# A change to a kernel

A Trainium2 kernel in Tile for eight cores. Each change is traced through the code before it is run; then its result is given, and at the end why.

## The inputs

From the reference program:

~~~python
kernel_name = 'mk_adaln_d1_jaxref_r8_e8062f'
~~~

The reference program's inputs, by name, type and shape, before any split over the cores:

~~~text
L0_attn_src: bfloat16 [4, 1024, 128]
L0_attn_ln1_g: bfloat16 [128]
L0_attn_ln1_b: bfloat16 [128]
L0_attn_ln2_g: bfloat16 [128]
L0_attn_ln2_b: bfloat16 [128]
L0_attn_W1: bfloat16 [128, 512]
L0_attn_b1: bfloat16 [512]
L0_attn_W2: bfloat16 [512, 128]
L0_attn_b2: bfloat16 [128]
L0_ffn_gate_w: bfloat16 [8, 128]
L0_ffn_w1: bfloat16 [8, 512, 128]
L0_ffn_b1: bfloat16 [8, 512]
L0_ffn_w2: bfloat16 [8, 128, 512]
L0_ffn_b2: bfloat16 [8, 128]
L0_ffn_sw1: bfloat16 [512, 128]
L0_ffn_sb1: bfloat16 [512]
L0_ffn_sw2: bfloat16 [128, 512]
L0_ffn_sb2: bfloat16 [128]
L0_c: bfloat16 [4, 128]
L0_wmod: bfloat16 [128, 768]
~~~

## The kernel

This version passes the check below.

~~~python
import numpy as np
import ml_dtypes
from concourse import bass, mybir
from concourse.libnrt import (
    PhysicalAddress,
    get_dma_mask_from_physical,
    logical_to_physical_core_id,
)
BF = mybir.dt.bfloat16
F32 = mybir.dt.float32
I32 = mybir.dt.int32
ACT = mybir.ActivationFunctionType
OP = mybir.AluOpType
AX = mybir.AxisListType
ET = mybir.EngineType
def input_shard_spec():
    return {
        "L0_attn_src": (("core_a", "core_b"), None, None),
        "L0_c": (("core_a", "core_b"), None),
    }
def _consts():
    ident = np.eye(128, dtype=np.float32)
    a = np.arange(128)[:, None]
    b = np.arange(64)[None, :]
    band = ((b <= a) & (a <= b + 64)).astype(np.float32)
    perm = np.zeros((2, 128, 128), np.float32)
    nsum = np.zeros((2, 128, 128), np.float32)
    for t in range(2):
        for gg in range(2):
            for r in range(32):
                perm[t, 32 * (2 * t + gg) + r, 64 * gg + r] = 1.0
            for i in range(4):
                head = 4 * (2 * t + gg) + i
                nsum[t, 8 * head : 8 * head + 8, 64 * gg + 32 + i] = -1.0
    mean = np.eye(128, dtype=np.float32)
    mean[127, :] = -1.0
    mean[:, 127] = 0.0
    wide = np.concatenate([ident, band, -1.0e30 * (1.0 - band), perm[0], perm[1], nsum[0], nsum[1], mean], axis=1)
    r = np.arange(128)
    cols = np.zeros((128, 12), np.float32)
    for gg in range(2):
        for i in range(4):
            q = r - 64 * gg
            cols[:, 4 * gg + i] = ((q >= 8 * i) & (q < 8 * i + 8)) | (q == 32 + i)
    q = r % 64
    cols[:, 8] = q < 32
    cols[:, 9] = (q >= 32) & (q < 36)
    cols[:, 10] = r < 127
    cols[:, 11] = r == 127
    par = np.zeros((2, 128, 10), np.float32)
    for h in range(2):
        t = 64 * np.arange(8)[None, :] + np.arange(128)[:, None]
        ok = (t >= 32) & (t < 544)
        if h == 1:
            ok |= t < 32
        else:
            ok |= t >= 544
        par[h, :, :8] = ok
        par[h, :, 8] = h
        par[h, :, 9] = 1 - h
    wide = np.concatenate([wide.astype(ml_dtypes.bfloat16), cols.view(ml_dtypes.bfloat16)], axis=1)
    return wide, par.reshape(256, 10)
def kernel(tc, ins, outs):
    nc = tc.nc
    V, S, G, T, Y = nc.vector, nc.scalar, nc.gpsimd, nc.tensor, nc.sync
    out = outs[0]
    wide_np, par_np = _consts()
    wide_d = nc.inline_tensor(wide_np, name="k_wide")
    par_d = nc.inline_tensor(par_np, name="k_par")
    x = ins["L0_attn_src"].rearrange("b s d -> (b s) d")
    pid = V.partition_id()
    hb = pid % 2
    with (
        tc.sbuf_pool(name="sb", bufs=1) as sb,
        tc.psum_pool(name="ps", bufs=1) as ps,
    ):
        BUFS = {"big": 2, "hd": 2, "o": 1, "y": 1, "tp0": 1, "tp1": 1}
        def bank(shape, tag, dt=F32):
            return ps.tile(shape, dt, name="ps_" + tag, tag=tag, bufs=BUFS[tag])
        def tp_tile(h, shape):
            return bank(shape, "tp%d" % h, BF)
        xm = sb.tile([128, 4, 128], BF, name="xm")
        xnh = sb.tile([128, 128], BF, name="xnh")
        ones = sb.tile([128, 128], BF, name="ones")
        xa = sb.tile([128, 8, 128], BF, name="xa")
        xh = sb.tile([64, 128], BF, name="xh")
        par2 = sb.tile([128, 2, 10], F32, name="par2")
        par = sb.tile([128, 10], F32, name="par")
        wide = sb.tile([128, 920], BF, name="wide")
        kc = sb.tile([128, 10], F32, name="kc")
        onec = sb.tile([128, 1], BF, name="onec")
        SEL = sb.tile([128, 2, 2, 128], BF, name="SEL")
        ccol = sb.tile([128, 1], BF, name="ccol")
        wmod = sb.tile([128, 768], BF, name="wmod")
        rst = sb.tile([128, 128], BF, name="rst")
        bz = sb.tile([128, 9, 512], BF, name="bz")
        zero = sb.tile([128, 512], BF, name="zero")
        b2a = sb.tile([128, 128], BF, name="b2a")
        b2r = sb.tile([128, 128], BF, name="b2r")
        g2b = sb.tile([128, 2, 128], BF, name="g2b")
        W1 = sb.tile([128, 512], BF, name="W1")
        W2 = sb.tile([128, 4, 128], BF, name="W2")
        w1T = sb.tile([128, 9, 512], BF, name="w1T")
        w2T = sb.tile([128, 4, 9, 128], BF, name="w2T")
        every = sb.tile([128, 7, 2, 2, 128], BF, name="every")
        G.memset(kc[:, 0:1], float(np.exp(-1.0)))
        G.memset(kc[:, 1:2], 1e-5)
        G.memset(kc[:, 2:4], -0.5)
        for k, v in enumerate((1.0, 0.0, 1.0, 0.0, 1.44, 0.09)):
            G.memset(kc[:, 4 + k : 5 + k], v)
        G.memset(onec[:], 1.0)
        G.memset(xnh[:], 0.0)
        for t_ in (b2a, b2r, rst):
            G.memset(t_[:], 0.0)
        V.memset(bz[:], 0.0)
        G.memset(zero[:], 0.0)
        G.memset(ones[:], 1.0)
        G.memset(SEL[:], 0.0)
        S.preload_act_table_set("natural_log_exp_and_others")
        def row(name):
            return ins[name].rearrange("(a d) -> a d", a=1)
        Y.dma_start(out=xa[:], in_=x.rearrange("(i p) d -> p i d", p=128))
        Y.dma_start(out=xh[:], in_=x[480:544, :])
        Y.dma_start(out=par2[:], in_=par_d.rearrange("(h p) n -> p h n", h=2))
        S.dma_start(out=ccol[:], in_=ins["L0_c"].rearrange("a (p o) -> p (a o)", o=1))
        S.dma_start(out=wmod[:], in_=ins["L0_wmod"][:, :])
        S.dma_start(out=wide[:], in_=wide_d[:, :])
        def load_w1(lo, hi):
            src = ins["L0_ffn_sw1"][:, :] if lo == 8 else ins["L0_ffn_w1"][lo:hi].rearrange("e f d -> (e f) d")
            Y.dma_start_transpose(out=w1T[:, lo:hi, :].rearrange("p e f -> p (e f)").unsqueeze(1), in_=src)
        def load_w2(lo, hi):
            src = ins["L0_ffn_sw2"][:, :] if lo == 8 else ins["L0_ffn_w2"][lo:hi].rearrange("e d f -> (e d) f")
            Y.dma_start_transpose(out=w2T[:, :, lo:hi, :].rearrange("p c e d -> p c (e d)"), in_=src)
        load_w1(8, 9)
        load_w1(0, 2)
        Y.dma_start(out=bz[127:128, 8, :], in_=row("L0_ffn_sb1"))
        Y.dma_start(out=bz[127:128, 0:8, :], in_=ins["L0_ffn_b1"].rearrange("(a e) f -> a e f", a=1))
        load_w2(8, 9)
        Y.dma_start(out=g2b[:, 0, :], in_=ins["L0_attn_ln2_g"][:].partition_broadcast(128))
        Y.dma_start(out=g2b[:, 1, :], in_=ins["L0_attn_ln2_b"][:].partition_broadcast(128))
        Y.dma_start(out=b2a[0:8, :], in_=ins["L0_ffn_b2"][:, :])
        Y.dma_start(out=b2a[8:9, :], in_=row("L0_ffn_sb2"))
        Y.dma_start(out=b2r[0:1, :], in_=row("L0_attn_b2"))
        Y.dma_start(out=rst[0:1, :], in_=row("L0_attn_ln1_g"))
        Y.dma_start(out=rst[1:2, :], in_=row("L0_attn_ln1_b"))
        Y.dma_start(out=rst[2:10, :], in_=ins["L0_ffn_gate_w"][:, :])
        Y.dma_start(out=rst[10:14, :], in_=ins["L0_attn_b1"].rearrange("(c p) -> c p", p=128))
        Y.dma_start(out=W1[:], in_=ins["L0_attn_W1"][:, :])
        Y.dma_start(out=W2[:], in_=ins["L0_attn_W2"].rearrange("(c p) d -> p c d", p=128))
        load_w2(0, 2)
        load_w1(2, 8)
        load_w2(2, 8)
        cols = wide[:, 896:920].bitcast(F32)
        mean = wide[:, 768:896]
        ident = wide[:, 0:128]
        band = wide[:, 128:192]
        negb = wide[:, 192:256]
        perm = [wide[:, 256:384], wide[:, 384:512]]
        nsum = [wide[:, 512:640], wide[:, 640:768]]
        def rstd(out_, var):
            S.activation(out=out_, in_=var, func=ACT.Ln, bias=kc[0 : out_.shape[0], 1:2])
            S.activation(out=out_, in_=out_, func=ACT.Exp, scale=-0.5)
        def stats(mv, src, name):
            p = src.shape[0]
            st = sb.tile([128, 6], F32, name=name)
            V.bn_stats(out=st[0:p, :], in_=src)
            V.bn_aggr(out=mv, in_=st[0:p, :])
        th = sb.tile([128, 1], F32, name="th")
        sil = sb.tile([128, 3], BF, name="sil")
        mv1 = sb.tile([128, 5, 2], F32, name="mv1")
        rs1 = sb.tile([128, 5], F32, name="rs1")
        nm1 = sb.tile([128, 5], F32, name="nm1")
        st1 = sb.tile([128, 5, 6], F32, name="st1")
        xn = sb.tile([128, 4, 128], BF, name="xn")
        cs = sb.tile([128, 4], F32, name="cs")
        halo = sb.tile([128, 2, 2], F32, name="halo")
        lim = sb.tile([128, 2], F32, name="lim")
        okb = sb.tile([128, 2], BF, name="okb")
        oki = sb.tile([1, 1], I32, name="oki")
        hT = [sb.tile([128, 320], BF, name="hT%d" % h) for h in range(2)]
        sq = [sb.tile([128, 256], BF, name="sq%d" % h) for h in range(2)]
        rows = sb.tile([128, 2, 128], F32, name="rows")
        arow = sb.tile([128, 2, 128], F32, name="arow")
        G.tensor_tensor(out=th[:], in0=kc[:, 0:1], in1=ccol[:], op=OP.pow)
        def warm(n, w=512, tag="hd"):
            wp = bank([128, 512], tag)
            for _ in range(n):
                T.matmul(wp[:, 0:w], lhsT=zero[:, 0:128], rhs=zero[:, 0:w], start=True, stop=True)
        with tc.manual_schedule(engines={ET.DVE, ET.Activation, ET.PE}):
            V.memset(mv1[:, 4, :], 1.0)
            V.tensor_copy(out=xm[:], in_=xa[:, bass.ds(hb * 4, 4), :])
            V.bn_stats(out=st1[:, 0, :], in_=xm[:, 0, :])
            V.bn_stats(out=st1[:, 1, :], in_=xm[:, 1, :])
            V.tensor_scalar(out=th[:], in0=th[:], scalar1=1.0, scalar2=None, op0=OP.add)
            V.bn_stats(out=st1[0:64, 4, :], in_=xh[:])
            V.reciprocal(out=th[:], in_=th[:])
            V.bn_stats(out=st1[:, 2, :], in_=xm[:, 2, :])
            V.tensor_tensor(out=sil[:, 0:1], in0=ccol[:], in1=th[:], op=OP.mult)
            V.tensor_tensor(out=th[:], in0=ccol[:], in1=th[:], op=OP.mult)
            V.bn_stats(out=st1[:, 3, :], in_=xm[:, 3, :])
            V.tensor_tensor(out=th[:], in0=th[:], in1=sil[:, 0:1], op=OP.subtract)
            V.bn_aggr(out=mv1[:, 0, :], in_=st1[:, 0, :])
            V.bn_aggr(out=mv1[:, 1, :], in_=st1[:, 1, :])
            V.tensor_copy(out=sil[:, 1:2], in_=th[:])
            V.bn_aggr(out=mv1[0:64, 4, :], in_=st1[0:64, 4, :])
            V.bn_aggr(out=mv1[:, 2, :], in_=st1[:, 2, :])
            V.tensor_tensor(out=sil[:, 2:3], in0=th[:], in1=sil[:, 1:2], op=OP.subtract)
            V.bn_aggr(out=mv1[:, 3, :], in_=st1[:, 3, :])
            rstd(rs1[:], mv1[:, :, 1])
            modp = bank([128, 4], "o")
            for k, src in enumerate((1, 0, 4, 3)):
                for q in range(3):
                    T.matmul(modp[:, k : k + 1], lhsT=wmod[:, 128 * src : 128 * src + 128], rhs=sil[:, q : q + 1], start=(q == 0), stop=(q == 2))
            V.tensor_copy(out=par[:], in_=par2[:, bass.ds(hb, 1), :].rearrange("p a n -> p (a n)"))
            V.scalar_tensor_tensor(out=nm1[:], in0=mv1[:, :, 0], scalar=-1.0, in1=rs1[:], op0=OP.mult, op1=OP.mult)
            V.tensor_scalar(out=xn[:, 0, :], in0=xm[:, 0, :], scalar1=mv1[:, 0, 0:1], scalar2=rs1[:, 0:1], op0=OP.subtract, op1=OP.mult)
            V.tensor_scalar(out=xn[:, 1, :], in0=xm[:, 1, :], scalar1=mv1[:, 1, 0:1], scalar2=rs1[:, 1:2], op0=OP.subtract, op1=OP.mult)
            for i in (2, 3):
                S.activation(out=xn[:, i, :], in_=xm[:, i, :], func=ACT.Identity, scale=rs1[:, i : i + 1], bias=nm1[:, i : i + 1])
            V.tensor_tensor(out=cs[:], in0=modp[:], in1=kc[:, 4:8], op=OP.add)
            V.tensor_tensor(out=lim[:], in0=cs[:, 0:2], in1=cs[:, 0:2], op=OP.mult)
            V.tensor_scalar(out=halo[:, 0, :], in0=cs[:, 0:2], scalar1=par[:, 8:9], scalar2=None, op0=OP.mult)
            V.tensor_tensor(out=okb[:], in0=lim[:], in1=kc[:, 8:10], op=OP.is_le)
            V.tensor_scalar(out=xnh[0:64, :], in0=xh[:], scalar1=mv1[0:64, 4, 0:1], scalar2=rs1[0:64, 4:5], op0=OP.subtract, op1=OP.mult)
            Mx = sb.tile([128, 128], BF, name="Mx")
            G.tensor_scalar(out=Mx[:], in0=mean, scalar1=cs[:, 2:3], scalar2=None, op0=OP.mult)
            G.tensor_copy(out=Mx[:, 127:128], in_=cs[:, 3:4])
            okp = bank([128, 1], "y")
            tp = tp_tile(0, [128, 640])
            tph = tp[:, 512:640]
            for i in range(2):
                T.transpose(tp[:, 128 * i : 128 * i + 128], xn[:, i, :], ident)
            T.matmul(okp[:], lhsT=okb[:, 0:1].to_broadcast([128, 128]), rhs=onec[:], start=True, stop=False)
            T.matmul(okp[:], lhsT=okb[:, 1:2].to_broadcast([128, 128]), rhs=onec[:], start=False, stop=True)
            T.transpose(tp[:, 256:384], xn[:, 2, :], ident)
            T.transpose(tph, xnh[:], ident)
            T.transpose(tp[:, 384:512], xn[:, 3, :], ident)
            warm(2)
            tphs = tph[:, bass.ds(32 - hb * 32, 32)]
            V.tensor_copy(out=oki[:], in_=okp[0:1, :])
            V.tensor_scalar(out=hT[0][:, 32:320], in0=tp[:, 0:288], scalar1=cs[:, 0:1], scalar2=cs[:, 1:2], op0=OP.mult, op1=OP.add)
            V.tensor_scalar(out=hT[0][:, 0:32], in0=tphs, scalar1=halo[:, 0, 0:1], scalar2=halo[:, 0, 1:2], op0=OP.mult, op1=OP.add)
            V.tensor_scalar(out=halo[:, 1, :], in0=cs[:, 0:2], scalar1=par[:, 9:10], scalar2=None, op0=OP.mult)
            V.tensor_tensor(out=sq[0][:], in0=hT[0][:, 32:288], in1=hT[0][:, 32:288], op=OP.mult)
            S.activation(out=sq[1][:], in_=tp[:, 256:512], func=ACT.Square, scale=cs[:, 0:1], bias=cs[:, 1:2])
            S.activation(out=hT[1][:, 0:288], in_=tp[:, 224:512], func=ACT.Identity, scale=cs[:, 0:1], bias=cs[:, 1:2])
            okr = nc.values_load(oki[0:1, 0:1], engines=[ET.PE, ET.DVE, ET.Pool], min_val=0, max_val=256)
            ops0 = [bank([128, 320], "big") for _ in range(2)]
            for t in range(2):
                T.matmul(ops0[t][:], lhsT=perm[t], rhs=hT[0][:], start=True, stop=False)
            warm(1, 256)
        def fold(e, tag):
            wp = bank([128, 512], tag)
            T.matmul(wp[:], lhsT=Mx[:], rhs=w1T[:, e, :], start=True, stop=True)
            return wp
        def fold2(e, tag):
            wp = bank([128, 512], tag)
            T.matmul(wp[:], lhsT=ident, rhs=bz[:, e, :], start=True, stop=False)
            T.matmul(wp[:], lhsT=Mx[:], rhs=w1T[:, e, :], start=False, stop=True)
            return wp
        def folded2(e, wp):
            S.copy(out=w1T[:, e, :], in_=wp[:])
        def folded(e, wp):
            V.tensor_tensor(out=w1T[:, e, :], in0=wp[:], in1=bz[:, e, :], op=OP.add)
        with tc.If(okr < 256):
            V.tensor_scalar(out=hT[1][:, 288:320], in0=tphs, scalar1=halo[:, 1, 0:1], scalar2=halo[:, 1, 1:2], op0=OP.mult, op1=OP.add)
            hm = sb.tile([128, 16], F32, name="hm")
            V.tensor_reduce(out=hm[:], in_=ident.rearrange("p (h d) -> p h d", d=8), axis=AX.X, op=OP.add)
            neg = sb.tile([128, 192], F32, name="neg")
            G.memset(neg[:], 0.0)
            G.affine_select(out=neg[:], in_=neg[:], pattern=[[1, 192]], compare_op=OP.is_ge, fill=-3.0e38, base=0, channel_multiplier=-1)
            G.affine_select(out=neg[:], in_=neg[:], pattern=[[-1, 192]], compare_op=OP.is_ge, fill=-3.0e38, base=64, channel_multiplier=1)
            for h in range(2):
                for i in range(2):
                    mx = sb.tile([128, 16], F32, name="mx", tag="mx", bufs=2)
                    for hd in range(16):
                        hq = sb.tile([128, 128], BF, name="hq", tag="hq", bufs=2)
                        V.tensor_scalar(out=hq[:], in0=hT[h][:, 32 + 128 * i : 160 + 128 * i], scalar1=hm[:, hd : hd + 1], scalar2=None, op0=OP.mult)
                        sc = bank([128, 192], "hd")
                        T.matmul(sc[:], lhsT=hq[:], rhs=hT[h][:, 128 * i : 128 * i + 192], start=True, stop=True)
                        sm = sb.tile([128, 192], F32, name="sm", tag="sm", bufs=2)
                        V.tensor_tensor(out=sm[:], in0=sc[:], in1=neg[:], op=OP.add)
                        V.tensor_reduce(out=mx[:, hd : hd + 1], in_=sm[:], axis=AX.X, op=OP.max)
                    mf = sb.tile([128, 16, 8], BF, name="mf", tag="mf", bufs=2)
                    V.memset(mf[:], 0.0)
                    V.tensor_copy(out=mf[:, :, 0], in_=mx[:])
                    mt = tp_tile(1, [128, 128])
                    T.transpose(mt[:], mf[:].rearrange("p h d -> p (h d)"), ident)
                    V.tensor_copy(out=sq[h][:, 128 * i : 128 * i + 128], in_=mt[:])
        mv2 = [sb.tile([128, 2, 2], F32, name="mv2%d" % h) for h in range(2)]
        KA = [sb.tile([128, 2, 320], BF, name="KA%d" % h) for h in range(2)]
        QR = [sb.tile([128, 2, 256], BF, name="QR%d" % h) for h in range(2)]
        QX = [sb.tile([128, 2, 8, 256], BF, name="QX%d" % h) for h in range(2)]
        VW = [sb.tile([128, 4, 16, 9], BF, name="VW%d" % h) for h in range(2)]
        def keys(h, t, src):
            S.activation(out=KA[h][:, t, :], in_=src[:], func=ACT.Identity, scale=cols[:, 8:9], bias=cols[:, 9:10])
        def expand(h, i):
            if h == 0 and i == 7:
                S.activation(out=QX[h][:, :, i, :], in_=QR[h][:], func=ACT.Identity, scale=cols[:, i : i + 1])
            else:
                V.tensor_scalar(out=QX[h][:, :, i, :], in0=QR[h][:], scalar1=cols[:, i : i + 1], scalar2=None, op0=OP.mult)
        def values_t(h):
            tpv = tp_tile(1 - h, [128, 4, 128])
            for j in range(4):
                T.transpose(tpv[:, j, :], hT[h][:, 64 * j : 64 * j + 128], ident)
            return tpv
        def values(h, tpv):
            V.tensor_copy(out=VW[h][:, :, :, 0:8], in_=tpv[:].rearrange("p j (h d) -> p j h d", d=8))
            G.tensor_copy(out=VW[h][:, :, :, 8], in_=par[:, 4 * h : 4 * h + 4].unsqueeze(2).to_broadcast([128, 4, 16]))
        def score(h, u):
            j, t = divmod(u, 2)
            big = bank([128, 8, 64], "hd" if (h, u) in ((0, 3), (0, 5), (0, 7), (1, 2)) else "big")
            pe_mask = True
            T.matmul(big[:], lhsT=KA[h][:, t, 64 * j : 64 * j + 128], rhs=QX[h][:, t, :, 64 * j : 64 * j + 64], start=True, stop=not pe_mask)
            P2 = sb.tile([128, 8, 64], BF, name="P2", tag="P2", bufs=6)
            if pe_mask:
                T.matmul(big[:], lhsT=ident, rhs=negb.unsqueeze(1).to_broadcast([128, 8, 64]), start=False, stop=True)
                S.activation(out=P2[:], in_=big[:], func=ACT.Exp)
            else:
                P = sb.tile([128, 8, 64], BF, name="P", tag="P", bufs=3)
                S.activation(out=P[:], in_=big[:], func=ACT.Exp)
                V.tensor_tensor(out=P2[:], in0=P[:], in1=band.unsqueeze(1).to_broadcast([128, 8, 64]), op=OP.mult)
            return P2
        def weigh(h, u, P2, oT):
            j, t = divmod(u, 2)
            for i in range(4):
                pr = 4 * t + i
                T.matmul(
                    oT[:, j % 2, pr, :],
                    lhsT=P2[:, 2 * i : 2 * i + 2, :].rearrange("p a q -> p (a q)"),
                    rhs=VW[h][:, j, 2 * pr : 2 * pr + 2, :].rearrange("p a d -> p (a d)"),
                    start=True, stop=True,
                )
        def normalise(h, ti, oT):
            n = normal(h, ti, oT)
            next(n)
            return next(n)
        def normal(h, ti, oT):
            rden = sb.tile([128, 2, 8, 2], F32, name="rden%d%d" % (h, ti))
            att = sb.tile([128, 2, 8, 2, 8], BF, name="att%d%d" % (h, ti))
            o5 = oT[:].rearrange("p w a (b d) -> p w a b d", d=9)
            V.reciprocal(out=rden[:], in_=o5[:, :, :, :, 8])
            yield
            for w in range(2):
                V.tensor_tensor(out=att[:, w], in0=o5[:, w, :, :, 0:8], in1=rden[:, w].unsqueeze(3).to_broadcast([128, 8, 2, 8]), op=OP.mult)
            yield att
        def merge(h, ti, att, y1):
            T.matmul(y1[:, ti, :], lhsT=hT[h][:, 32 + 128 * ti : 160 + 128 * ti], rhs=ident, start=True, stop=False)
            for hp in range(2):
                dst = y1[:, ti, :].rearrange("p (a b d) -> p a b d", b=2, d=8)[:, :, hp, :]
                for w in range(2):
                    T.matmul(dst, lhsT=SEL[:, w, hp, :], rhs=att[:, w, :, hp, :], start=False, stop=(w == 1 and hp == 1))
            if h == 0:
                stats(mv2[h][:, ti, :], y1[:, ti, :], "st2%d%d" % (h, ti))
        def rstd2(out_, mv, name):
            if name.endswith("0"):
                return rstd(out_, mv[:, :, 1])
            ve = sb.tile([128, 2], F32, name=name)
            G.tensor_scalar(out=ve[:], in0=mv[:, :, 1], scalar1=1e-5, scalar2=None, op0=OP.add)
            G.tensor_tensor(out=out_, in0=ve[:], in1=kc[:, 2:4], op=OP.pow)
        acc = [sb.tile([128, 2, 128], F32, name="acc%d" % h) for h in range(2)]
        xT = [sb.tile([128, 256], BF, name="xT%d" % h) for h in range(2)]
        h4T = [sb.tile([128, 256], BF, name="h4T%d" % h) for h in range(2)]
        def chain(h, y1):
            rs2 = sb.tile([128, 2], F32, name="rs2%d" % h)
            rstd2(rs2[:], mv2[h], "ve2%d" % h)
            xn2 = sb.tile([128, 2, 128], BF, name="xn2%d" % h)
            yield
            tp2 = tp_tile(1, [128, 2, 128])
            for i in range(2):
                V.tensor_scalar(out=xn2[:, i, :], in0=y1[:, i, :], scalar1=mv2[h][:, i, 0:1], scalar2=rs2[:, i : i + 1], op0=OP.subtract, op1=OP.mult)
            yield
            for i in range(2):
                T.transpose(tp2[:, i, :], xn2[:, i, :], ident)
            x1T = sb.tile([128, 256], BF, name="x1T%d" % h)
            yield
            V.tensor_scalar(out=x1T[:], in0=tp2[:].rearrange("p i n -> p (i n)"), scalar1=RT[:, 0:1], scalar2=RT[:, 1:2], op0=OP.mult, op1=OP.add)
            f1 = sb.tile([128, 4, 256], BF, name="f1%d" % h)
            yield
            fb = [bank([128, 2, 256], ("hd", "tp1")[c2]) for c2 in range(2)]
            for c in (2, 0, 3, 1):
                T.matmul(fb[c // 2][:, c % 2, :], lhsT=W1[:, 128 * c : 128 * c + 128], rhs=x1T[:], start=True, stop=True)
            yield
            for c in (2, 3):
                S.activation(out=f1[:, c, :], in_=fb[1][:, c % 2, :], func=ACT.Relu, bias=BT[:, c : c + 1])
            for c in (0, 1):
                V.tensor_scalar(out=f1[:, c, :], in0=fb[0][:, c, :], scalar1=BT[:, c : c + 1], scalar2=0.0, op0=OP.add, op1=OP.max)
            yield
            y2 = bank([128, 2, 128], "hd")
            mv3 = sb.tile([128, 2, 2], F32, name="mv3%d" % h)
            st3 = sb.tile([128, 2, 6], F32, name="st3%d" % h)
            rs3 = sb.tile([128, 2], F32, name="rs3%d" % h)
            T.matmul(y2[:], lhsT=ones[:], rhs=b2r[:].unsqueeze(1).to_broadcast([128, 2, 128]), start=True, stop=False)
            for i in range(2):
                T.matmul(y2[:, i, :], lhsT=x1T[:, 128 * i : 128 * i + 128], rhs=ident, start=False, stop=False)
                for c in range(4):
                    T.matmul(y2[:, i, :], lhsT=f1[:, c, 128 * i : 128 * i + 128], rhs=W2[:, c, :], start=False, stop=(i == 1 and c == 3))
            yield
            for i in range(2):
                V.bn_stats(out=st3[:, i, :], in_=y2[:, i, :])
            for i in range(2):
                V.bn_aggr(out=mv3[:, i, :], in_=st3[:, i, :])
            rstd2(rs3[:], mv3, "ve3%d" % h)
            yn = sb.tile([128, 2, 128], F32, name="yn%d" % h)
            mv4 = sb.tile([128, 2, 2], F32, name="mv4%d" % h)
            st4 = sb.tile([128, 2, 6], F32, name="st4%d" % h)
            rs4 = sb.tile([128, 2], F32, name="rs4%d" % h)
            yield
            for i in range(2):
                V.scalar_tensor_tensor(out=yn[:, i, :], in0=y2[:, i, :], scalar=mv3[:, i, 0:1], in1=Grow[:], op0=OP.subtract, op1=OP.mult)
            yield
            for i in range(2):
                V.scalar_tensor_tensor(out=acc[h][:, i, :], in0=yn[:, i, :], scalar=rs3[:, i : i + 1], in1=xB[:, 2 * h + i, :], op0=OP.mult, op1=OP.add)
            for i in range(2):
                V.bn_stats(out=st4[:, i, :], in_=acc[h][:, i, :])
            for i in range(2):
                V.bn_aggr(out=mv4[:, i, :], in_=st4[:, i, :])
            rstd2(rs4[:], mv4, "ve4%d" % h)
            xn4 = sb.tile([128, 2, 128], BF, name="xn4%d" % h)
            yield
            tp4 = tp_tile(1, [128, 2, 128])
            for i in range(2):
                V.tensor_scalar(out=xn4[:, i, :], in0=acc[h][:, i, :], scalar1=mv4[:, i, 0:1], scalar2=rs4[:, i : i + 1], op0=OP.subtract, op1=OP.mult)
            yield
            for i in range(2):
                T.transpose(tp4[:, i, :], xn4[:, i, :], ident)
            yield
            V.tensor_scalar(out=xT[h][:], in0=tp4[:].rearrange("p i n -> p (i n)"), scalar1=cols[:, 10:11], scalar2=cols[:, 11:12], op0=OP.mult, op1=OP.add)
            V.tensor_scalar(out=h4T[h][:], in0=tp4[:].rearrange("p i n -> p (i n)"), scalar1=cs[:, 2:3], scalar2=cs[:, 3:4], op0=OP.mult, op1=OP.add)
        WE = [sb.tile([128, 2, 9], F32, name="we%d" % h) for h in range(2)]
        WET = [sb.tile([128, 2, 128], BF, name="weT%d" % h) for h in range(2)]
        WEB = [sb.tile([128, 2, 128], BF, name="web%d" % h) for h in range(2)]
        for h in range(2):
            G.memset(WEB[h][:], 0.0)
        def gate(h):
            we, weT = WE[h], WET[h]
            gp = bank([128, 2, 8], "tp0")
            for i in range(2):
                T.matmul(gp[:, i, :], lhsT=h4T[h][:, 128 * i : 128 * i + 128], rhs=gwT[:], start=True, stop=True)
            lg = sb.tile([128, 2, 8], F32, name="lg%d" % h)
            m8 = sb.tile([128, 2, 8], F32, name="m8%d" % h)
            ex = sb.tile([128, 2, 8], F32, name="ex%d" % h)
            en = sb.tile([128, 2, 8], F32, name="en%d" % h)
            den = sb.tile([128, 2], F32, name="den%d" % h)
            lr = sb.tile([128, 2, 8], F32, name="lr%d" % h)
            web = WEB[h]
            yield
            V.tensor_copy(out=lg[:], in_=gp[:])
            for i in range(2):
                V.max(out=m8[:, i, :], in_=lg[:, i, :])
            yield
            V.tensor_tensor(out=ex[:], in0=lg[:], in1=m8[:, :, 0:1].to_broadcast([128, 2, 8]), op=OP.subtract)
            S.activation(out=ex[:], in_=ex[:], func=ACT.Tanh, scale=0.5)
            V.memset(m8[:, :, 2:8], 3.0e38)
            for i in range(2):
                V.match_replace(out=lr[:, i, :], in_to_replace=m8[:, i, :], in_values=lg[:, i, :], imm_value=-3.0e38)
            yield
            V.memset(we[:, :, 8:9], 1.0)
            V.tensor_tensor(out=lr[:], in0=lr[:], in1=lg[:], op=OP.not_equal)
            yield
            V.tensor_scalar(out=en[:], in0=ex[:], scalar1=-1.0, scalar2=1.0, op0=OP.mult, op1=OP.add)
            yield
            V.reciprocal(out=en[:], in_=en[:])
            yield
            V.scalar_tensor_tensor(out=ex[:], in0=ex[:], scalar=1.0, in1=en[:], op0=OP.add, op1=OP.mult)
            yield
            V.tensor_reduce(out=den[:], in_=ex[:], axis=AX.X, op=OP.add)
            yield
            V.reciprocal(out=den[:], in_=den[:])
            yield
            V.tensor_tensor(out=ex[:], in0=ex[:], in1=den[:].unsqueeze(2).to_broadcast([128, 2, 8]), op=OP.mult)
            yield
            V.tensor_tensor(out=we[:, :, 0:8], in0=ex[:], in1=lr[:], op=OP.mult)
            V.tensor_copy(out=web[:, :, 0:9], in_=we[:])
            yield
            tpw = tp_tile(0, [128, 2, 128])
            for i in range(2):
                T.transpose(tpw[:, i, :], web[:, i, :], ident)
            yield
            V.tensor_copy(out=weT[:], in_=tpw[:])
        fin = [sb.tile([128, 2, 128], BF, name="fin%d" % h) for h in range(2)]
        order = [0, 1, 2, 8, 3, 4, 5, 6, 7]
        hids, counts = {}, {"y": 0, "h": 0}
        def hidden(h, e, part):
            if h == 0:
                if part == 0:
                    hids[h, e] = sb.tile([128, 4, 256], BF, name="hid", tag="hid", bufs=4)
                hid = hids[h, e]
                hd = bank([128, 2, 256], "big")
                for u in range(2):
                    c = 2 * part + u
                    T.matmul(hd[:, u, :], lhsT=w1T[:, e, 128 * c : 128 * c + 128], rhs=xT[0][:], start=True, stop=True)
                S.activation(out=hid[:, 2 * part : 2 * part + 2, :], in_=hd[:], func=ACT.Gelu)
            else:
                hid = hids[h, e, part] = sb.tile([128, 4, 128], BF, name="hidb", tag="hidb", bufs=8)
                hd = bank([128, 4, 128], ("big", "hd")[counts["h"] // 2 % 2])
                counts["h"] += 1
                for c in range(4):
                    T.matmul(hd[:, c, :], lhsT=w1T[:, e, 128 * c : 128 * c + 128], rhs=xT[1][:, 128 * part : 128 * part + 128], start=True, stop=True)
                S.activation(out=hid[:], in_=hd[:], func=ACT.Gelu)
        yps = {}
        odd = sb.tile([128, 2, 128], F32, name="odd")
        YB = dict(zip(order, ("o", "y", "o", "y", "hd", "o", "y", "tp1", "o")))
        def project(h, e, i):
            if h == 0:
                if i == 0:
                    yps[e] = bank([128, 2, 128], YB[e])
                dst, hid = yps[e][:, i, :], hids[h, e][:, :, 128 * i : 128 * i + 128]
            else:
                yb = bank([128, 128], ("y", "tp1", "o", "tp0")[counts["y"] % 4])
                counts["y"] += 1
                dst, hid = yb[:], hids[h, e, i][:]
            for c in range(4):
                T.matmul(dst, lhsT=hid[:, c, :], rhs=w2T[:, c, e, :], start=(c == 0), stop=(c == 3 and e != 8))
            if e == 8:
                T.matmul(dst, lhsT=WET[h][:, i, :], rhs=b2a[:], start=False, stop=True)
            k = order.index(e)
            w, a = WE[h][:, i, e : e + 1], acc[h][:, i, :]
            def add():
                if h == 0 or (k not in (1, 3) or (i == 1 and k == 3)):
                    V.scalar_tensor_tensor(out=(fin if k == 8 else acc)[h][:, i, :], in0=dst, scalar=w, in1=a, op0=OP.mult, op1=OP.add)
                elif k == 1:
                    V.tensor_scalar(out=odd[:, i, :], in0=dst, scalar1=w, scalar2=None, op0=OP.mult)
                else:
                    V.scalar_tensor_tensor(out=odd[:, i, :], in0=dst, scalar=w, in1=odd[:, i, :], op0=OP.mult, op1=OP.add)
                if h == 1 and k == (4, 2)[i]:
                    V.tensor_tensor(out=a, in0=a, in1=odd[:, i, :], op=OP.add)
            return add
        def y1_tile():
            return bank([128, 2, 128], "hd")
        with tc.manual_schedule(engines={ET.DVE, ET.Activation, ET.PE}):
            for t in range(2):
                T.matmul(ops0[t][:, 32:288], lhsT=nsum[t], rhs=sq[0][:], start=False, stop=True)
            for t in range(2):
                S.copy(out=QR[0][:, t, :], in_=ops0[t][:, 32:288])
            tpvA = values_t(0)
            rowp = bank([128, 2, 128], "y")
            for k, src in enumerate((2, 5)):
                for q in range(3):
                    T.matmul(rowp[:, k, :], lhsT=sil[:, q : q + 1].to_broadcast([128, 128]), rhs=wmod[:, 128 * src : 128 * src + 128], start=(q == 0), stop=(q == 2))
            for t in range(2):
                keys(0, t, ops0[t])
            for i in range(8):
                expand(0, i)
            S.copy(out=rows[:], in_=rowp[:])
            S.activation(out=arow[:], in_=rowp[:], func=ACT.Abs)
            g1 = sb.tile([128, 2, 128], F32, name="g1")
            gbr = sb.tile([128, 128], BF, name="gbr")
            G.tensor_scalar(out=arow[:], in0=arow[:], scalar1=0.25, scalar2=None, op0=OP.max)
            G.tensor_scalar(out=g1[:], in0=rows[:], scalar1=0.0, scalar2=2.0, op0=OP.is_ge, op1=OP.mult)
            G.tensor_scalar(out=g1[:], in0=g1[:], scalar1=-1.0, scalar2=None, op0=OP.add)
            G.tensor_tensor(out=g1[:], in0=g1[:], in1=arow[:], op=OP.mult)
            G.tensor_copy(out=gbr[:], in_=g1[:, 1, :])
            for w in range(2):
                for hp in range(2):
                    G.tensor_copy(out=SEL[64 * hp : 64 * hp + 64, w, hp, 64 * w : 64 * w + 64], in_=wide[64 * hp : 64 * hp + 64, 64 * hp : 64 * hp + 64])
            Grow = sb.tile([128, 128], BF, name="Grow")
            Brow = sb.tile([128, 128], F32, name="Brow")
            G.tensor_tensor(out=Grow[:], in0=g1[:, 0, :], in1=g2b[:, 0, :], op=OP.mult)
            G.tensor_tensor(out=Brow[:], in0=g1[:, 0, :], in1=g2b[:, 1, :], op=OP.mult)
            xB = sb.tile([128, 4, 128], F32, name="xB")
            G.tensor_tensor(out=xB[:], in0=xm[:], in1=Brow[:].unsqueeze(1).to_broadcast([128, 4, 128]), op=OP.add)
            G.tensor_tensor(out=b2a[:], in0=b2a[:], in1=g1[:, 1, :], op=OP.mult)
            for e in (8, 0, 1, 2, 3, 4, 5, 6, 7):
                G.tensor_tensor(out=w2T[:, :, e, :], in0=w2T[:, :, e, :], in1=gbr[:].unsqueeze(1).to_broadcast([128, 4, 128]), op=OP.mult)
            values(0, tpvA)
            w8 = fold(8, "hd")
            w0 = fold(0, "hd")
            p, q = {}, {}
            p[0] = score(0, 0)
            V.tensor_scalar(out=hT[1][:, 288:320], in0=tphs, scalar1=halo[:, 1, 0:1], scalar2=halo[:, 1, 1:2], op0=OP.mult, op1=OP.add)
            p[1] = score(0, 1)
            ops1 = []
            for t in range(2):
                ops1.append(bank([128, 320], ("tp0", "y")[t]))
                T.matmul(ops1[t][:], lhsT=perm[t], rhs=hT[1][:], start=True, stop=False)
                T.matmul(ops1[t][:, 32:288], lhsT=nsum[t], rhs=sq[1][:], start=False, stop=True)
                V.tensor_copy(out=QR[1][:, t, :], in_=ops1[t][:, 32:288])
            folded(8, w8)
            folded(0, w0)
            p[2] = score(0, 2)
            oT0 = bank([128, 2, 8, 18], "o")
            weigh(0, 0, p[0], oT0)
            keys(1, 0, ops1[0])
            p[3] = score(0, 3)
            weigh(0, 1, p[1], oT0)
            tpb = tp_tile(1, [128, 128])
            T.transpose(tpb[:], rst[:], ident)
            RT = sb.tile([128, 2], F32, name="RT")
            BT = sb.tile([128, 4], F32, name="BT")
            gwT = sb.tile([128, 8], BF, name="gwT")
            for i in range(4):
                expand(1, i)
            p[4] = score(0, 4)
            weigh(0, 2, p[2], oT0)
            tpvB = values_t(1)
            keys(1, 1, ops1[1])
            p[5] = score(0, 5)
            weigh(0, 3, p[3], oT0)
            for i in range(4, 8):
                expand(1, i)
            V.tensor_copy(out=RT[:], in_=tpb[:, 0:2])
            V.tensor_copy(out=gwT[:], in_=tpb[:, 2:10])
            V.tensor_copy(out=BT[:], in_=tpb[:, 10:14])
            att0 = normalise(0, 0, oT0)
            p[6] = score(0, 6)
            oT1 = bank([128, 2, 8, 18], "y")
            weigh(0, 4, p[4], oT1)
            p[7] = score(0, 7)
            weigh(0, 5, p[5], oT1)
            y1A = y1_tile()
            merge(0, 0, att0, y1A)
            w1 = fold(1, "tp1")
            weigh(0, 6, p[6], oT1)
            weigh(0, 7, p[7], oT1)
            q[0] = score(1, 0)
            q[1] = score(1, 1)
            q[2] = score(1, 2)
            att1 = normalise(0, 1, oT1)
            values(1, tpvB)
            folded(1, w1)
            merge(0, 1, att1, y1A)
            w5 = fold2(5, "tp1")
            rs2 = sb.tile([128, 2], F32, name="rs20")
            rstd(rs2[:], mv2[0][:, :, 1])
            folded2(5, w5)
            w2 = fold(2, "hd")
            q[3] = score(1, 3)
            xn2 = sb.tile([128, 2, 128], BF, name="xn20")
            tp2 = tp_tile(0, [128, 2, 128])
            for i in range(2):
                V.tensor_scalar(out=xn2[:, i, :], in0=y1A[:, i, :], scalar1=mv2[0][:, i, 0:1], scalar2=rs2[:, i : i + 1], op0=OP.subtract, op1=OP.mult)
            for i in range(2):
                T.transpose(tp2[:, i, :], xn2[:, i, :], ident)
            x1T = sb.tile([128, 256], BF, name="x1T0")
            V.tensor_scalar(out=x1T[:], in0=tp2[:].rearrange("p i n -> p (i n)"), scalar1=RT[:, 0:1], scalar2=RT[:, 1:2], op0=OP.mult, op1=OP.add)
            q[4] = score(1, 4)
            oT = bank([128, 2, 8, 18], "o")
            for u in range(4):
                weigh(1, u, q[u], oT)
            f1 = sb.tile([128, 4, 256], BF, name="f10")
            fb = [bank([128, 2, 256], ("y", "tp1")[c2]) for c2 in range(2)]
            for c in (2, 0, 3, 1):
                T.matmul(fb[c // 2][:, c % 2, :], lhsT=W1[:, 128 * c : 128 * c + 128], rhs=x1T[:], start=True, stop=True)
            folded(2, w2)
            w6 = fold2(6, "hd")
            for c in (2, 3):
                S.activation(out=f1[:, c, :], in_=fb[1][:, c % 2, :], func=ACT.Relu, bias=BT[:, c : c + 1])
            for c in (0, 1):
                V.tensor_scalar(out=f1[:, c, :], in0=fb[0][:, c, :], scalar1=BT[:, c : c + 1], scalar2=0.0, op0=OP.add, op1=OP.max)
            att0 = normalise(1, 0, oT)
            folded2(6, w6)
            y2 = bank([128, 2, 128], "tp0")
            T.matmul(y2[:], lhsT=ones[:], rhs=b2r[:].unsqueeze(1).to_broadcast([128, 2, 128]), start=True, stop=False)
            for i in range(2):
                T.matmul(y2[:, i, :], lhsT=x1T[:, 128 * i : 128 * i + 128], rhs=ident, start=False, stop=False)
            mv3 = sb.tile([128, 2, 2], F32, name="mv30")
            rs3 = sb.tile([128, 2], F32, name="rs30")
            for i in range(2):
                for c in (0, 2, 1, 3):
                    T.matmul(y2[:, i, :], lhsT=f1[:, c, 128 * i : 128 * i + 128], rhs=W2[:, c, :], start=False, stop=(i == 1 and c == 3))
            q[5] = score(1, 5)
            w3 = fold2(3, "tp1")
            st3 = sb.tile([128, 2, 6], F32, name="st30")
            for i in range(2):
                V.bn_stats(out=st3[:, i, :], in_=y2[:, i, :])
            for i in range(2):
                V.bn_aggr(out=mv3[:, i, :], in_=st3[:, i, :])
            rstd(rs3[:], mv3[:, :, 1])
            folded2(3, w3)
            q[6] = score(1, 6)
            oT = bank([128, 2, 8, 18], "o")
            weigh(1, 4, q[4], oT)
            q[7] = score(1, 7)
            weigh(1, 5, q[5], oT)
            w7 = fold2(7, "y")
            yn = sb.tile([128, 2, 128], F32, name="yn0")
            mv4 = sb.tile([128, 2, 2], F32, name="mv40")
            st4 = sb.tile([128, 2, 6], F32, name="st40")
            rs4 = sb.tile([128, 2], F32, name="rs40")
            for i in range(2):
                V.scalar_tensor_tensor(out=yn[:, i, :], in0=y2[:, i, :], scalar=mv3[:, i, 0:1], in1=Grow[:], op0=OP.subtract, op1=OP.mult)
            for i in range(2):
                V.scalar_tensor_tensor(out=acc[0][:, i, :], in0=yn[:, i, :], scalar=rs3[:, i : i + 1], in1=xB[:, i, :], op0=OP.mult, op1=OP.add)
            for i in range(2):
                V.bn_stats(out=st4[:, i, :], in_=acc[0][:, i, :])
            for i in range(2):
                V.bn_aggr(out=mv4[:, i, :], in_=st4[:, i, :])
            rstd(rs4[:], mv4[:, :, 1])
            folded2(7, w7)
            dum = sb.tile([128, 2], F32, name="dum")
            S.activation(out=dum[:], in_=rs4[:], func=ACT.Gelu)
            weigh(1, 6, q[6], oT)
            weigh(1, 7, q[7], oT)
            y1B = y1_tile()
            merge(1, 0, att0, y1B)
            w4 = fold2(4, "tp1")
            folded2(4, w4)
            warm(2)
            nb = normal(1, 1, oT)
            next(nb)
            xn4 = sb.tile([128, 2, 128], BF, name="xn40")
            tp4 = tp_tile(0, [128, 2, 128])
            for i in range(2):
                V.tensor_scalar(out=xn4[:, i, :], in0=acc[0][:, i, :], scalar1=mv4[:, i, 0:1], scalar2=rs4[:, i : i + 1], op0=OP.subtract, op1=OP.mult)
                T.transpose(tp4[:, i, :], xn4[:, i, :], ident)
            att1 = next(nb)
            st2 = sb.tile([128, 2, 6], F32, name="st21")
            V.bn_stats(out=st2[:, 0, :], in_=y1B[:, 0, :])
            merge(1, 1, att1, y1B)
            V.tensor_scalar(out=xT[0][:], in0=tp4[:].rearrange("p i n -> p (i n)"), scalar1=cols[:, 10:11], scalar2=cols[:, 11:12], op0=OP.mult, op1=OP.add)
            V.tensor_scalar(out=h4T[0][:], in0=tp4[:].rearrange("p i n -> p (i n)"), scalar1=cs[:, 2:3], scalar2=cs[:, 3:4], op0=OP.mult, op1=OP.add)
            acts = []
            def accumulate(n):
                for _ in range(n):
                    acts.pop(0)()
            ga_, cb_ = gate(0), chain(1, y1B)
            units = [(e, i) for i in range(2) for e in order]
            def step(g):
                next(g, None)
            def h(k, part):
                hidden(0, order[k], part)
            def p(k, part):
                acts.append(project(0, order[k], part))
            def hb(*ks):
                for k in ks:
                    hidden(1, *units[k])
            h(0, 0)
            h(0, 1)
            V.bn_stats(out=st2[:, 1, :], in_=y1B[:, 1, :])
            for i in range(2):
                V.bn_aggr(out=mv2[1][:, i, :], in_=st2[:, i, :])
            step(cb_)
            step(ga_)
            step(ga_)
            h(1, 0)
            step(ga_)
            step(ga_)
            h(1, 1)
            step(cb_)
            step(ga_)
            step(ga_)
            p(0, 0)
            step(ga_)
            h(2, 0)
            step(cb_)
            p(0, 1)
            step(ga_)
            h(2, 1)
            step(cb_)
            step(ga_)
            p(1, 0)
            step(ga_)
            h(3, 0)
            step(cb_)
            step(ga_)
            step(cb_)
            step(ga_)
            p(1, 1)
            h(3, 1)
            step(ga_)
            step(cb_)
            accumulate(2)
            step(ga_)
            h(4, 0)
            step(cb_)
            accumulate(2)
            p(2, 0)
            h(4, 1)
            p(2, 1)
            step(cb_)
            h(5, 0)
            p(3, 0)
            accumulate(2)
            h(5, 1)
            p(3, 1)
            step(cb_)
            h(6, 0)
            accumulate(2)
            p(4, 0)
            h(6, 1)
            p(4, 1)
            h(7, 0)
            step(cb_)
            p(5, 0)
            accumulate(2)
            h(7, 1)
            p(5, 1)
            h(8, 0)
            step(cb_)
            step(cb_)
            h(8, 1)
            p(6, 0)
            gb_ = gate(1)
            hb(0)
            step(gb_)
            accumulate(2)
            p(6, 1)
            step(gb_)
            hb(1)
            step(gb_)
            p(7, 0)
            accumulate(1)
            step(gb_)
            p(7, 1)
            accumulate(1)
            step(gb_)
            step(gb_)
            hb(2)
            step(gb_)
            accumulate(1)
            step(gb_)
            hb(3)
            p(8, 0)
            step(gb_)
            accumulate(1)
            p(8, 1)
            step(gb_)
            hb(4)
            step(gb_)
            hb(5)
            acts.append(project(1, *units[0]))
            hb(6)
            acts.append(project(1, *units[1]))
            step(gb_)
            accumulate(2)
            step(gb_)
            done = 2
            for k in range(7, len(units) + 1):
                if k < len(units):
                    hb(k)
                for _ in range(2 if k - done > 2 else 1):
                    while len(acts) > 1:
                        acts.pop(0)()
                    acts.append(project(1, *units[done]))
                    done += 1
            while done < len(units):
                acts.append(project(1, *units[done]))
                acts.pop(0)()
                done += 1
            for f in acts:
                f()
        def dest(lo, hi, h, i):
            return out.rearrange("b (r h i p) d -> p (b r) h i d", r=2, h=2, p=128)[:, lo:hi, h, i, :]
        for h in range(2):
            for i in range(2):
                S.dma_start(out=dest(0, 1, h, i), in_=fin[h][:, i : i + 1, :])
        G.tensor_copy(out=every[0:1, 0, 0, 0, 0:2], in_=h4T[1][0:1, 0:2])
        with tc.collective(replica_groups=[list(range(8))], shared_outs=[every[:]], sems=3) as cc:
            for arm in tc.SwitchCoreId([ET.Pool, ET.SP], n=256):
                rank = arm.logical % 8
                par_ = arm.node_id_4 & 1
                base = arm.logical - rank
                phys = [logical_to_physical_core_id(base + r, par_, trn_type="TRN2") for r in range(8)]
                masks = [get_dma_mask_from_physical(phys[r], phys[0]) for r in range(8)]
                root = PhysicalAddress.from_phys(phys[0], node_id=arm.node_id_4)
                if rank == 0:
                    cc.wait_entry_barrier(synchronizes=[every[:]])
                inc = sum(bin(m).count("1") for m in masks[1:])
                for k, (h, tiles) in enumerate(((0, (0, 1)), (1, (0,)), (1, (1,)))):
                    ii = slice(tiles[0], tiles[-1] + 1)
                    if rank:
                        cc.remote_dma(
                            every[:, rank - 1, h, ii, :], fin[h][:, ii, :], remote_sem=cc.sems[k],
                            pid=root.pnc, routing_id=root.rid, dma_engine_mask=masks[rank],
                        )
                    else:
                        cc.wait_inc(cc.sems[k], inc, acquire=[every[:]])
                        for i in tiles:
                            Y.dma_start(out=dest(1, 8, h, i), in_=every[:, :, h, i, :])
~~~

## The check

Each version is built for the chip and then run in the instruction-level simulator with its race detector on. The run must end, and the outputs must be finite and agree with the reference within bounds. A version can fail by a data race, a semaphore race, a deadlock, NaN or inf, wrong values, a read of memory that it has not written, or a refusal by the build. The simulator fills memory that was never written with NaN and refuses most reads of bytes that still belong to an earlier tile. Tile gives a tile its slot at its first write; tiles of one tag take their slots in the order in which the code first writes them, while other ready work may be reordered; a deadlock over slots is found when the kernel is built.

## Change 1, to the kernel above

~~~diff
--- before.py
+++ after.py
@@ -226,29 +226,29 @@
             G.tensor_scalar(out=Mx[:], in0=mean, scalar1=cs[:, 2:3], scalar2=None, op0=OP.mult)
             G.tensor_copy(out=Mx[:, 127:128], in_=cs[:, 3:4])
             okp = bank([128, 1], "y")
-            tp = tp_tile(0, [128, 640])
-            tph = tp[:, 512:640]
+            tp = tp_tile(0, [128, 512])
+            tph = tp_tile(1, [128, 128])
             for i in range(2):
                 T.transpose(tp[:, 128 * i : 128 * i + 128], xn[:, i, :], ident)
             T.matmul(okp[:], lhsT=okb[:, 0:1].to_broadcast([128, 128]), rhs=onec[:], start=True, stop=False)
             T.matmul(okp[:], lhsT=okb[:, 1:2].to_broadcast([128, 128]), rhs=onec[:], start=False, stop=True)
             T.transpose(tp[:, 256:384], xn[:, 2, :], ident)
+            V.tensor_copy(out=oki[:], in_=okp[0:1, :])
+            V.tensor_scalar(out=hT[0][:, 32:320], in0=tp[:, 0:288], scalar1=cs[:, 0:1], scalar2=cs[:, 1:2], op0=OP.mult, op1=OP.add)
             T.transpose(tph, xnh[:], ident)
             T.transpose(tp[:, 384:512], xn[:, 3, :], ident)
-            warm(2)
+            warm(1)
             tphs = tph[:, bass.ds(32 - hb * 32, 32)]
-            V.tensor_copy(out=oki[:], in_=okp[0:1, :])
-            V.tensor_scalar(out=hT[0][:, 32:320], in0=tp[:, 0:288], scalar1=cs[:, 0:1], scalar2=cs[:, 1:2], op0=OP.mult, op1=OP.add)
             V.tensor_scalar(out=hT[0][:, 0:32], in0=tphs, scalar1=halo[:, 0, 0:1], scalar2=halo[:, 0, 1:2], op0=OP.mult, op1=OP.add)
             V.tensor_scalar(out=halo[:, 1, :], in0=cs[:, 0:2], scalar1=par[:, 9:10], scalar2=None, op0=OP.mult)
             V.tensor_tensor(out=sq[0][:], in0=hT[0][:, 32:288], in1=hT[0][:, 32:288], op=OP.mult)
+            V.tensor_scalar(out=hT[1][:, 288:320], in0=tphs, scalar1=halo[:, 1, 0:1], scalar2=halo[:, 1, 1:2], op0=OP.mult, op1=OP.add)
             S.activation(out=sq[1][:], in_=tp[:, 256:512], func=ACT.Square, scale=cs[:, 0:1], bias=cs[:, 1:2])
             S.activation(out=hT[1][:, 0:288], in_=tp[:, 224:512], func=ACT.Identity, scale=cs[:, 0:1], bias=cs[:, 1:2])
             okr = nc.values_load(oki[0:1, 0:1], engines=[ET.PE, ET.DVE, ET.Pool], min_val=0, max_val=256)
             ops0 = [bank([128, 320], "big") for _ in range(2)]
             for t in range(2):
                 T.matmul(ops0[t][:], lhsT=perm[t], rhs=hT[0][:], start=True, stop=False)
-            warm(1, 256)
         def fold(e, tag):
             wp = bank([128, 512], tag)
             T.matmul(wp[:], lhsT=Mx[:], rhs=w1T[:, e, :], start=True, stop=True)
@@ -263,7 +263,6 @@
         def folded(e, wp):
             V.tensor_tensor(out=w1T[:, e, :], in0=wp[:], in1=bz[:, e, :], op=OP.add)
         with tc.If(okr < 256):
-            V.tensor_scalar(out=hT[1][:, 288:320], in0=tphs, scalar1=halo[:, 1, 0:1], scalar2=halo[:, 1, 1:2], op0=OP.mult, op1=OP.add)
             hm = sb.tile([128, 16], F32, name="hm")
             V.tensor_reduce(out=hm[:], in_=ident.rearrange("p (h d) -> p h d", d=8), axis=AX.X, op=OP.add)
             neg = sb.tile([128, 192], F32, name="neg")
@@ -284,7 +283,7 @@
                     mf = sb.tile([128, 16, 8], BF, name="mf", tag="mf", bufs=2)
                     V.memset(mf[:], 0.0)
                     V.tensor_copy(out=mf[:, :, 0], in_=mx[:])
-                    mt = tp_tile(1, [128, 128])
+                    mt = bank([128, 128], "o", BF)
                     T.transpose(mt[:], mf[:].rearrange("p h d -> p (h d)"), ident)
                     V.tensor_copy(out=sq[h][:, 128 * i : 128 * i + 128], in_=mt[:])
         mv2 = [sb.tile([128, 2, 2], F32, name="mv2%d" % h) for h in range(2)]
@@ -568,7 +567,6 @@
             w0 = fold(0, "hd")
             p, q = {}, {}
             p[0] = score(0, 0)
-            V.tensor_scalar(out=hT[1][:, 288:320], in0=tphs, scalar1=halo[:, 1, 0:1], scalar2=halo[:, 1, 1:2], op0=OP.mult, op1=OP.add)
             p[1] = score(0, 1)
             ops1 = []
             for t in range(2):
~~~

### Trace

1. Hunks in order.
   - `tp` shrinks to `[128, 512]` BF in tag `tp0`, and `tph` becomes its own `[128, 128]` BF tile in `tp1`.
   - The `oki` copy and the `hT[0][:, 32:320]` write move ahead of two transposes. `warm(2)` becomes `warm(1)` and `warm(1, 256)` goes (tag `hd`).
   - The write of `hT[1][:, 288:320]` is placed after `sq[0]`. Its copies inside the `If` and after `score(0, 0)` are removed.
   - `mt` moves from `tp1` to tag `o`.

2. Space. `BUFS` sums to 2+2+1+1+1+1 = 8 banks, unchanged. `tp` is 1024 B, `tph` 256 B and `mt` 256 B per partition, each inside 2 KiB. SBUF is untouched.

3. Does the early `hT[0][:, 32:320]` read columns not yet written? It reads `tp[:, 0:288]`. The loop writes 0:128 and 128:256, and `T.transpose(tp[:, 256:384], xn[:, 2, :], ident)` now stands just above, covering 256:288. All 288 columns are written first.

4. Can that VectorE read collide with `T.transpose(tp[:, 384:512], ...)`, which writes the same bank? The Trainium skill's PSUM page makes a TensorE write beside a VectorE read of one bank and quadrant a collision even at disjoint columns. Tile serializes same-bank pairs of two engines within a tensor, so this transpose gets a wait on the read. `T.transpose(tph, ...)` goes to another bank and need not wait for it.

5. Does the new wait close a cycle in the manual order? PE: two transposes, two `okp` matmuls, transpose 2, `tph`, transpose 3, warm. VectorE: `okb`, `xnh`, `oki`, `hT[0][:, 32:320]`, then the `tphs` read. `oki` needs `okp`; the next needs transpose 2; both precede transpose 3 on PE. Transpose 3 waits only on a VectorE instruction whose needs are already met, and on ScalarE's `xn[:, 3, :]`, issued earlier. `tphs` needs `tph`, which needs `xnh`, earlier on VectorE. No cycle.

6. ScalarE reads `tp[:, 256:512]` and `tp[:, 224:512]` after transpose 3, itself after the VectorE read. VectorE's later PSUM reads there are of `tph`, now in another bank, so ACT and DVE no longer share one.

7. Are the operands of the moved `hT[1][:, 288:320]` ready? `halo[:, 1, :]` is written two instructions above, from `par[:, 9:10]`, and `tphs` is live. The dynamic window starts at 32 or 0 and spans 32 columns of 128: in bounds. ScalarE writes `hT[1][:, 0:288]`, so the two writes join at 288 without overlap. This now covers both branches. The `If` reads up to `128 + 192 = 320`, and `ops1` and `values_t(1)` (64·3+128 = 320) come later. The removed second write therefore leaves no column unwritten.

8. Slots for `tp1`: `tph`, then `tpvA` from `values_t(0)` (`1 - h` = 1), then `tpb`. The last reader of `tph` is now the `hT[1]` write before the `If`, so `tpvA` on PE does not wait on a later VectorE instruction. Had that reader stayed after `score(0, 0)`, it would sit behind `expand` and `values`, which need `tpvA`; the diff removes it. In `tp0`, `tp` is freed by ScalarE before `ops1[0]`.

9. Slots for `o`: `modp`, four `mt` tiles in the `If`, then `oT0`. `modp` is last read by `cs`, long before. Each `mt` is read by the `sq[h]` copy before the next transpose; h,i = (0,0), (0,1), (1,0), (1,1) use one slot in turn. `oT0` is first written after the `If`. No tile in `o` stays open across it. Transposes into `o` clear bits only in a bank with no open accumulation; `ops0` stays in `big`.

10. Warm matmuls: the output is never read and `zero` is filled by `G.memset`. Removing them leaves no consumer; `hd` only loses one occupant.

11. Operand form: `T.transpose(tph, xnh[:], ident)` now hands over the tile itself, where formerly `tph` was a slice. Other calls write `tpb[:]` or `mt[:]`. Whether the builder takes a bare tile is not decided by any printed line, and the Trainium skill does not say. It remains the one open risk, of a build refusal. The shape and dtype are right: `[128, 128]` BF from BF.

12. Weighing. The riskiest memory access is the early VectorE read of `tp` beside transpose 3 in one bank, closed by Tile's same-bank ordering, with steps 5 and 8 showing no cycle. Values are the same with either branch. The forecast is a pass, with the bare `tph` as the residual doubt.

Verdict before the run: it passes the check (chance of passing: 76 in 100).

### Result

The version passed the check.

## Why change 1 passed

A near version deadlocked:

~~~text
concourse.bass_interp.DeadlockException: Deadlock detected!
Tile mf_638 (needed by I-639, InstMemset from kernel.py::284) is waiting for a slot of tag 'mf' (without tag= or offset=, a tile's tag is its name) of pool 'sb' (bufs=2); all of that tag's slots are held by mf_400, mf_519.
Tile ps_tp1_403 (needed by I-404, InstMatmult from kernel.py::287) is waiting for a slot of tag 'tp1' of pool 'ps' (bufs=1); all of that tag's slots are held by ps_tp1_241.
If the tiles on a line above must be live at the same time, raise bufs= for their tag or give some of them another tag.
[cut]
~~~

From that version to this one:

~~~diff
--- before.py
+++ after.py
@@ -243,4 +243,5 @@
             V.tensor_scalar(out=halo[:, 1, :], in0=cs[:, 0:2], scalar1=par[:, 9:10], scalar2=None, op0=OP.mult)
             V.tensor_tensor(out=sq[0][:], in0=hT[0][:, 32:288], in1=hT[0][:, 32:288], op=OP.mult)
+            V.tensor_scalar(out=hT[1][:, 288:320], in0=tphs, scalar1=halo[:, 1, 0:1], scalar2=halo[:, 1, 1:2], op0=OP.mult, op1=OP.add)
             S.activation(out=sq[1][:], in_=tp[:, 256:512], func=ACT.Square, scale=cs[:, 0:1], bias=cs[:, 1:2])
             S.activation(out=hT[1][:, 0:288], in_=tp[:, 224:512], func=ACT.Identity, scale=cs[:, 0:1], bias=cs[:, 1:2])
@@ -263,5 +264,4 @@
             V.tensor_tensor(out=w1T[:, e, :], in0=wp[:], in1=bz[:, e, :], op=OP.add)
         with tc.If(okr < 256):
-            V.tensor_scalar(out=hT[1][:, 288:320], in0=tphs, scalar1=halo[:, 1, 0:1], scalar2=halo[:, 1, 1:2], op0=OP.mult, op1=OP.add)
             hm = sb.tile([128, 16], F32, name="hm")
             V.tensor_reduce(out=hm[:], in_=ident.rearrange("p (h d) -> p h d", d=8), axis=AX.X, op=OP.add)
@@ -284,5 +284,5 @@
                     V.memset(mf[:], 0.0)
                     V.tensor_copy(out=mf[:, :, 0], in_=mx[:])
-                    mt = tp_tile(1, [128, 128])
+                    mt = bank([128, 128], "o", BF)
                     T.transpose(mt[:], mf[:].rearrange("p h d -> p (h d)"), ident)
                     V.tensor_copy(out=sq[h][:, 128 * i : 128 * i + 128], in_=mt[:])
@@ -568,5 +568,4 @@
             p, q = {}, {}
             p[0] = score(0, 0)
-            V.tensor_scalar(out=hT[1][:, 288:320], in0=tphs, scalar1=halo[:, 1, 0:1], scalar2=halo[:, 1, 1:2], op0=OP.mult, op1=OP.add)
             p[1] = score(0, 1)
             ops1 = []
~~~

The easiest place to break was the one `tp1` slot. The change gives `tph` a tile of its own in that tag, and `BUFS` allows one buffer. A tile holds its slot until its last access, so every reader of `tphs` must be issued before the next `tp1` tile is first written.

The near version shows the failure. It kept `V.tensor_scalar(out=hT[1][:, 288:320], in0=tphs, ...)` inside the `If` and again after `p[0] = score(0, 0)`, and took `mt = tp_tile(1, [128, 128])`. The message says `ps_tp1_403`, needed by a matmult at the `mt` transpose, waits while `ps_tp1_241` holds the slot; that holder is `tph`, the only `tp1` tile written before the first `mt`. Its last reader came after the `If`, so `mt` inside the `If` could never get the slot. The `mf` line is likely the consequence: both `mf` buffers wait for their transposes.

Here the write stands right after `sq[0]`, the later two are gone, and `tph` is dead before the `If`. `tpvA` from `values_t(0)` then gets the slot too. `mt` moves to `o`, between `modp`, last read by `cs`, and `oT0`, first written after the `If`. The slot rule comes from the message and the check's text.

On a chip. No chip run of this version is shown, and a pass in the simulator leaves that open.

The trace in hindsight. The forecast was right. Step 8 decided it, naming the old reader after `score(0, 0)` as what would have blocked `tpvA`; it did not name the sooner block, `mt` in `tp1` inside the `If`, though step 9 cleared `mt` in `o`. Step 8 is wrong that `expand` needs `tpvA`: `expand(0, i)` reads `QR[0]`, and only `values` reads `tpvA`, which is enough for the block it describes. Step 6 is right about the reads it names, those after transpose 3, but its close, "so ACT and DVE no longer share one", is too wide: VectorE's earlier read of `tp[:, 0:288]` is in the bank that ScalarE reads at `tp[:, 256:512]`, and the two are kept apart by transpose 3, which waits for the first and precedes the second. Step 11 left a bare `tph` operand open; the pass settles that the builder takes it. It rested on no printed line.

To carry over. When a slice of a PSUM tile becomes its own tile in a one-buffer tag, find its last reader and check that it is issued before the next tile of that tag is first written, and, for a tile written before an `If` whose body first writes the next one, that it is issued before the `If`.
